# A change to a kernel

A Trainium2 kernel in raw Bass. Each change is traced through the code before it is run; then its result is given, and at the end why.

## The inputs

From the reference program:

~~~python
kernel_name = 'mk_macaron_d1_jaxref_r4_6ec191'
_drawn_inputs = setup_inputs
def setup_inputs(seed: int=0):
    np.random.seed(seed)
    _w = jnp.asarray
    def _L0_attn_setup():
        import jax, jax.numpy as jnp
        import numpy as np
        import math
        D_MODEL = 256
        NUM_HEADS = 16
        HEAD_DIM = D_MODEL // NUM_HEADS
        key = jax.random.key(seed)
        k_x, k_qkv, k_o = jax.random.split(key, 3)
        B, S = (2, 512)
        x = jax.random.normal(k_x, (B, S, D_MODEL), dtype=jnp.float32)
        sigma_qkv = math.sqrt(2.0 / (D_MODEL + 3 * D_MODEL))
        w_qkv = jax.random.truncated_normal(k_qkv, -3.0, 3.0, (3 * D_MODEL, D_MODEL), dtype=jnp.float32) * sigma_qkv
        sigma_o = math.sqrt(2.0 / (D_MODEL + D_MODEL))
        w_out = jax.random.truncated_normal(k_o, -3.0, 3.0, (D_MODEL, D_MODEL), dtype=jnp.float32) * sigma_o
        return {'x': x, 'w_qkv': w_qkv, 'w_out': w_out}
    _L0_attn_in = _L0_attn_setup()
    def _L0_ffn_setup():
        import jax, jax.numpy as jnp
        import numpy as np
        K = 2
        key = jax.random.key(seed)
        ks = jax.random.split(key, 9)
        B, S, D, O, E = (4, 256, 256, 256, 8)
        sc = 0.02
        return {'x': jax.random.normal(ks[0], (B, S, D), dtype=jnp.float32), 'gate_w': jax.random.normal(ks[1], (D, E), dtype=jnp.float32) * sc, 'gate_b': jax.random.normal(ks[2], (E,), dtype=jnp.float32) * sc, 'w1': jax.random.normal(ks[3], (E, D, O), dtype=jnp.float32) * sc, 'b1': jax.random.normal(ks[4], (E, O), dtype=jnp.float32) * sc, 'w2': jax.random.normal(ks[5], (E, O, O), dtype=jnp.float32) * sc, 'b2': jax.random.normal(ks[6], (E, O), dtype=jnp.float32) * sc, 'w3': jax.random.normal(ks[7], (E, O, O), dtype=jnp.float32) * sc, 'b3': jax.random.normal(ks[8], (E, O), dtype=jnp.float32) * sc}
    _L0_ffn_in = _L0_ffn_setup()
    _d = {'L0_attn_x': _L0_attn_in['x'], 'L0_attn_w_qkv': _L0_attn_in['w_qkv'], 'L0_attn_w_out': _L0_attn_in['w_out'], 'L0_ffn_gate_w': _L0_ffn_in['gate_w'], 'L0_ffn_gate_b': _L0_ffn_in['gate_b'], 'L0_ffn_w1': _L0_ffn_in['w1'], 'L0_ffn_b1': _L0_ffn_in['b1'], 'L0_ffn_w2': _L0_ffn_in['w2'], 'L0_ffn_b2': _L0_ffn_in['b2'], 'L0_ffn_w3': _L0_ffn_in['w3'], 'L0_ffn_b3': _L0_ffn_in['b3']}
    _x0 = _d['L0_attn_x']
    _d['L0_attn_x'] = jax.random.normal(jax.random.fold_in(jax.random.key(seed), 1), (1, 4096, 256), dtype=_x0.dtype)
    del _x0
    return _d
def setup_inputs(seed=0):
    import zlib
    import numpy as np
    out = dict(_drawn_inputs(seed))
    spreads = {}
    factors = {'L0_ffn_gate_w': 8.0,
     'L0_ffn_gate_b': 8.0,
     'L0_ffn_w1': 8.0,
     'L0_ffn_b1': 8.0,
     'L0_ffn_w2': 8.0,
     'L0_ffn_b2': 8.0,
     'L0_ffn_w3': 8.0,
     'L0_ffn_b3': 8.0}
    for name, (base, spread) in spreads.items():
        noise = np.random.default_rng([zlib.crc32(name.encode()), seed]).standard_normal(out[name].shape)
        drawn = base * np.exp(spread * noise) if base else spread * noise
        out[name] = jnp.asarray(drawn.astype(out[name].dtype))
    for name, factor in factors.items():
        out[name] = (out[name] * factor).astype(out[name].dtype)
    return out
~~~

## The kernel

This version passes the check below. Parts that the changes do not touch are left out, as marked.

~~~python
from contextlib import ExitStack
import concourse.bass as bass
from concourse import mybir
F32 = mybir.dt.float32
BF16 = mybir.dt.bfloat16
U32 = mybir.dt.uint32
I32 = mybir.dt.int32
ALU = mybir.AluOpType
ACT = mybir.ActivationFunctionType
AX_X = mybir.AxisListType.X
REDUCE = bass.bass_isa.ReduceOp
P = 128
S = 4096
D = 256
NT = S // P
KD = D // P
H = 16
HD = D // H
E = 8
# ... lines 20 to 22 left out
NEG = -3.0e38
TILE = 256
# ... lines 25 to 36 left out
QB = 512
NJ = S // QB
TPJ = QB // P
K_PARTS = (3, 2, 1)
QK_ROWS = sum(K_PARTS) * HD
# ... lines 42 to 58 stand in the diff
CHUNKS = [(ob, sc) for sc in range(NJ) for ob in (0, KD)] + [(ob, sc) for ob in (1, KD + 1) for sc in range(NJ)]
EARLY_CHUNKS = 2 * NJ
NEXT_CHUNKS = 6
ROUTE = ["logits", "col_max", "shifted", "col_sum", "inv_sum", "probs"]
# ... lines 63 to 70 left out
ROUTED = {name: n + 1 for n, name in enumerate(ROUTE)}
STAGES = [(0, 0)] + [s for j in range(N_TILES + LAYERS) for s in ((j - 1, 2), (j, 1), (j + 1, 0))
                     if 0 <= s[0] < N_TILES]
STAGED = {s: n + 1 for n, s in enumerate(STAGES)}
def hots_by_vector(b):
# ... lines 76 to 81 stand in the diff
        yield "begin_chunk", begun
        begun += 1
        if begun - ended > 1:
            yield "end_chunk", ended
# ... lines 86 to 132 stand in the diff
    def wait_ge(self, sem, value):
        if value > self.had.get(sem.name, 0):
            self.eng.wait_ge(sem, value)
            self.had[sem.name] = value
class Signals:
    def __init__(self, nc, ctx):
        def one(name):
            return ctx.enter_context(nc.semaphore(name))
        def many(name, count):
            return [one(f"{name}{i}") for i in range(count)]
        self.const = one("constants")
# ... lines 144 to 151 left out
        self.tr, self.feat = many("transposed", 3), many("feat_copied", 3)
# ... lines 153 to 161 left out
        self.weighted, self.v_part = many("weighted", 2), many("v_partial", 2)
        self.v_tr, self.v_rows, self.v_mm, self.v_half = (many("v_tr", 2), many("v_rows", 2), many("v_mm", 2),
                                                          many("v_half", 2))
        self.combined, self.x_added = many("combined", 2), many("x_added", 2)
        self.proj, self.part1, self.rest1 = one("proj_mm"), one("part1"), one("rest1")
        self.part2, self.part3 = one("part2"), one("part3")
# ... lines 168 to 178 stand in the diff
    with ExitStack() as ctx:
        sig = Signals(nc, ctx)
        def sb(name, shape, dt=F32):
            return ctx.enter_context(nc.sbuf_tensor(name, shape, dt))
        x_res = sb("x_res", [P, NT, D])
        rows = sb("rows", [P, NT, ROW])
        feat = sb("feat", [P, KD, S])
        phase = sb("phase", [P, E * LAYERS * WROW])
        work = sb("work", [P, WORK])
        ident = sb("ident", [P, P])
        ident_bf = sb("ident_bf", [P, P], BF16)
        stats = sb("stats", [P, NT, 6])
        mean_var = sb("mean_var", [P, NT, 2])
        rstd = sb("rstd", [P, 2, NT])
        w_qkv_sb = sb("w_qkv_sb", [P, KD, 3 * D])
# ... lines 194 to 203 stand in the diff
        carry = sb("carry", [P, E, NT])
        lo_ids = sb("lo_ids", [P, P], BF16)
# ... lines 206 to 208 left out
        tile_steps = sb("tile_steps", [P, S // TILE])
# ... lines 210 to 219 left out
        probs = fcarve(NT * E).rearrange("p (i e) -> p i e", e=E)
# ... lines 221 to 239 left out
        def carve(n):
            wat[0] += n
            assert wat[0] <= WORK
            return work[:, wat[0] - n:wat[0]]
# ... lines 244 to 250 left out
        w_pick = carve(2 * TS * E).rearrange("p (b u e) -> p b u e", b=2, u=TS)
        w_col = carve(2 * TS).rearrange("p (b u) -> p b u", b=2)
        hot_lo = work[:, 0:HOT_RING * P // 2].bitcast(BF16).rearrange("p (b s) -> p b s", b=HOT_RING)
        hot_hi = work[:, HOT_RING * P // 2:HOT_RING * (P + N_SUB) // 2].bitcast(BF16).rearrange(
            "p (b s) -> p b s", b=HOT_RING)
        def bf(ap):
# ... lines 257 to 269 stand in the diff
        at_v += SPLIT_BF * 3 * QB // 2
        split_f = phase[:, at_v:at_v + SPLIT_F * QB].rearrange("p (b s) -> p b s", b=SPLIT_F)
        heads = rows[:, :, 0:D]
# ... lines 273 to 281 stand in the diff
        @block.gpsimd
        def _(eng):
            need = Waits(eng)
            def const(ins):
                ins.then_inc(sig.const, 1)
                n_const[0] += 1
            def after():
                need.wait_ge(sig.const, n_const[0])
            def triangle(t, value, op, fill):
                after()
                const(eng.memset(t, value))
                after()
                const(eng.affine_select(out=t, in_=t, compare_op=op, fill=fill, base=0, pattern=[[-1, P]],
# ... lines 295 to 301 stand in the diff
            after()
            const(eng.memset(zeros_bf[:, :], 0.0))
            zeros_at[0] = n_const[0]
            after()
            const(eng.memset(carry[:, :, :], 1.0))
            after()
# ... lines 308 to 322 left out
            after()
            const(eng.tensor_copy(token_code_bits[:, :], work[:, NT:2 * NT]))
            iota(tile_steps, [[TILE, S // TILE]])
            iota(tile_ids, [[1, N_TILES]])
            iota(tile_col, [[0, 1]], mult=1)
            iota(expert_ids, [[1, E]])
# ... lines 329 to 334 stand in the diff
                need.wait_ge(sig.routed[f], ROUTED["col_max"])
                eng.partition_all_reduce(pe_col(1), pe_col(0), P, REDUCE.max).then_inc(sig.reduced[f], 1)
                need.wait_ge(sig.routed[f], ROUTED["col_sum"])
                eng.partition_all_reduce(pe_col(3), pe_col(2), P, REDUCE.add).then_inc(sig.reduced[f], 1)
                for c in range(TOP):
                    need.wait_ge(sig.routed[f], ROUTED[f"digit_lo{c}"])
                    for i in range(0, NT, 3):
                        b = c * NT + i
                        if f == 1:
                            need.wait_ge(sig.pv, PV_ALL)
                        need.wait_ge(sig.inverse[f], b - HOT_RING + 1)
                        eng.tensor_scalar(hot_hi[:, b % HOT_RING], hi_ids[:, :], small[:, 5 + 3 * c, i:i + 1],
                                          token_code[:, i:i + 1], ALU.is_equal, ALU.mult).then_inc(sig.hot_g[f], 1)
# ... lines 348 to 370 left out
            def attention():
                need.wait_ge(sig.staged[0], len(STAGES))
                eng.memset(v_aug[:, :, :, HD:VW], 1.0).then_inc(sig.ones, 1)
# ... lines 374 to 376 left out
                for b in range(2):
                    need.wait_ge(sig.ones, 1 + b)
                    eng.memset(stack[QK_ROWS:QK_ROWS + M_PARTS, b, 1, :], 1.0).then_inc(sig.ones, 1)
                need.wait_ge(sig.ones, 3)
                eng.memset(maxima, NEG).then_inc(sig.ones, 1)
                for n in range(EARLY_CHUNKS):
                    part3(n)
                for what, n in attention_steps():
# ... lines 385 to 395 stand in the diff
                        lo = (t - TPJ * j) * P
                        if lo >= 0:
                            need.wait_ge(sig.exp, n + 1)
                            eng.affine_select(
                                out=p_ring[:, n % P_RING, lo:lo + P], in_=p_ring[:, n % P_RING, lo:lo + P],
                                compare_op=ALU.is_ge, fill=0.0, base=0, pattern=[[1, P]], channel_multiplier=-1,
                            ).then_inc(sig.causal, 1)
# ... lines 403 to 408 left out
        def _(eng):
# ... lines 410 to 412 left out
            def load_experts(f):
                if f == 1:
                    need.wait_ge(sig.pv, PV_ALL)
# ... lines 416 to 433 left out
            def load_stack(h):
                last = EARLY_CHUNKS if h < H // KD else len(CHUNKS)
# ... lines 436 to 441 left out
                need.wait_ge(sig.scores_t, PER_HEAD * (h - 1))
                r = 0
                for part, count in enumerate(K_PARTS):
                    q_rows = parts_dram[0, part, h * HD:(h + 1) * HD, :].unsqueeze(0).to_broadcast([count, HD, S])
                    k_rows = parts_dram[1, 0:count, h * HD:(h + 1) * HD, :]
                    for c, src in enumerate((q_rows, k_rows)):
                        eng.dma_start(stack[r * HD:(r + count) * HD, h % 2, c, :], src).then_inc(sig.stack[h % 2], 16)
# ... lines 449 to 457 left out
            for what, n in attention_steps():
                if what == "end_chunk":
# ... lines 460 to 465 stand in the diff
                need.wait_ge(sig.x_added[1], (g + 1) * GRP // 2)
                eng.dma_start(out_rows[:, g * GRP:(g + 1) * GRP, :],
# ... lines 468 to 471 left out
        def _(eng):
# ... lines 473 to 477 left out
            need.wait_ge(sig.const, zeros_at[0])
# ... lines 479 to 485 left out
            def copy_feat(n, g):
# ... lines 487 to 490 left out
                for i0 in range(g * GRP, (g + 1) * GRP, 4):
                    for k in range(KD):
                        m = i0 // 4 * KD + k
                        need.wait_ge(sig.tr[n], 4 * (m + 1))
                        eng.activation(feat[:, k, i0 * P:(i0 + 4) * P], bank[k][:, :],
                                       ACT.Copy).then_inc(sig.feat[n], 1)
# ... lines 497 to 516 left out
            def tiles(f):
# ... lines 518 to 520 left out
                for n in range(N_TILES + LAYERS):
# ... lines 522 to 528 left out
                    if j < N_TILES:
                        need.wait_ge(sig.xt[f], 4 * (j + 1))
                        need.wait_ge(sig.layer[f][0], j - 1)
                        eng.activation(acts[:, 0, j % 2].rearrange("p k s -> p (k s)"), bank[0][:, :],
                                       ACT.Copy).then_inc(sig.xt_copy[f], 1)
                        need.wait_ge(sig.w_tr[f], TS * (j + 1))
                        need.wait_ge(sig.weighted[f], KD * (j - W_RING + 1))
                        eng.activation(w_row[:, j % W_RING], bank[1][:, 0:TILE], ACT.Copy).then_inc(sig.w_row[f], 1)
# ... lines 537 to 544 left out
            def part1(n, bk):
# ... lines 546 to 549 left out
                eng.activation(split_bf[:, b, 0], bank[bk][:, :], ACT.Copy).then_inc(sig.part1, 1)
            def part2(n):
                need.wait_ge(sig.rest1, n + 1)
                eng.activation(split_bf[:, n % SPLIT_BF, 1], split_f[:, n % SPLIT_F], ACT.Copy).then_inc(sig.part2, 1)
            def project(g):
                for i in range(g * GRP, (g + 1) * GRP):
                    need.wait_ge(sig.v_proj, KD * (i + 1))
                    need.wait_ge(sig.staged[0], len(STAGES))
                    eng.activation(v_aug[:, i, :, 0:HD], bank[6 + i % 2][:, 0:D].rearrange("p (h d) -> p h d", h=H),
                                   ACT.Copy).then_inc(sig.v_copy, 1)
# ... lines 560 to 563 left out
            def attention():
                part2(EARLY_CHUNKS - 1)
                for what, n in attention_steps():
                    if what == "begin_chunk":
# ... lines 568 to 599 stand in the diff
                    eng.activation(feat[:, k, 4 * n * P:4 * (n + 1) * P], bank[H_BANKS[m % len(H_BANKS)]][:, :],
                                   ACT.Copy).then_inc(sig.heads_copy, 1)
            def attended(g):
                for n in range(2 * g, 2 * g + 2):
                    if n == 0:
# ... lines 605 to 611 stand in the diff
            layer_norm(1, nothing, project)
            attention()
# ... lines 614 to 617 left out
        def _(eng):
            need = Waits(eng)
            def transpose_rows(n, g):
                need.wait_ge(sig.const, n_const[0])
                for i0 in range(g * GRP, (g + 1) * GRP, 4):
                    for k in range(KD):
                        m = i0 // 4 * KD + k
                        need.wait_ge(sig.feat[n], m - 1)
# ... lines 626 to 628 left out
                        if n == 2:
                            need.wait_ge(sig.exp, ITEMS)
                        for i in range(i0, i0 + 4):
                            need.wait_ge(sig.normed[n], i + 1)
                            eng.transpose(bank[k][:, (i - i0) * P:(i - i0 + 1) * P], rows[:, i, k * P:(k + 1) * P],
                                          ident[:, :]).then_inc(sig.tr[n], 1)
# ... lines 635 to 671 left out
            def layer(f, j, l):
                if not 0 <= j < N_TILES:
                    return
                b, bk = j % 2, 2 + l
# ... lines 676 to 686 left out
                for m in range(KD):
                    for k in range(KD):
                        mm = eng.matmul(bank[bk][:, m * TILE:(m + 1) * TILE],
# ... lines 690 to 706 left out
            def tiles(f):
# ... lines 708 to 717 left out
                for m in range(KD):
                    eng.transpose(bank[5][0:N_TILES, m * P:(m + 1) * P], v_part[:, m, :],
                                  ident[:, :]).then_inc(sig.v_tr[f], 1)
# ... lines 721 to 724 left out
            def combine(f, g):
                need.wait_ge(sig.v_half[f], 1)
                need.wait_ge(sig.chosen_copy[f], NT // 4)
                for i0 in range(g * GRP, (g + 1) * GRP, 2):
                    bk = 4 + i0 // 2 % 2
# ... lines 730 to 739 left out
            def project(g):
                need.wait_ge(sig.attw, 32)
                need.wait_ge(sig.feat[1], 2 * KD * (g + 1))
                need.wait_ge(sig.routed[0], ROUTED["code"])
                for i in range(g * GRP, (g + 1) * GRP):
                    need.wait_ge(sig.v_copy, i - 1)
                    for k in range(KD):
                        eng.matmul(bank[6 + i % 2][:, 0:D], feat[:, k, i * P:(i + 1) * P], w_qkv_sb[:, k, 2 * D:3 * D],
                                   start=(k == 0), stop=(k == KD - 1)).then_inc(sig.v_proj, 1)
                for n in range(4 * g, 4 * (g + 1)):
                    need.wait_ge(sig.rest1, n - 1)
# ... lines 751 to 815 stand in the diff
                        need.wait_ge(sig.exp, n - len(S_BANKS) + 1)
                        eng.matmul(bank[S_BANKS[n % len(S_BANKS)]][:, lo:QB],
# ... lines 818 to 839 stand in the diff
                    for i in range(4 * n, 4 * n + 4):
                        eng.transpose(bank[H_BANKS[m % len(H_BANKS)]][:, (i - 4 * n) * P:(i - 4 * n + 1) * P],
                                      rows[:, i, k * P:(k + 1) * P], ident[:, :]).then_inc(sig.heads_tr, 1)
            def attended(g):
                for n in range(2 * g, 2 * g + 2):
# ... lines 845 to 848 left out
                    for i2 in range(4 * n, 4 * n + 4, 2):
                        need.wait_ge(sig.heads_copy, KD * (n + 1))
                        need.wait_ge(sig.acc, len(UNITS))
                        need.wait_ge(sig.attended, i2 // 2 - 1)
                        bk = 4 + i2 // 2 % 2
                        for i in (i2, i2 + 1):
                            for k in range(KD):
# ... lines 856 to 862 stand in the diff
            layer_norm(1, lambda g: combine(0, g), project)
            attention()
# ... lines 865 to 870 left out
        def _(eng):
            need = Waits(eng)
            def statistics(n, g):
# ... lines 874 to 887 left out
                eng.tensor_scalar(rstd[:, 0, a:b], mean_var[:, a:b, 1], EPS, None, ALU.add).then_inc(sig.eps[n], 1)
            def normalise(n, g):
                a, b = g * GRP, (g + 1) * GRP
                need.wait_ge(sig.sqrt[n], g + 1)
                eng.reciprocal(rstd[:, 0, a:b], rstd[:, 1, a:b]).then_inc(sig.rstd[n], 1)
# ... lines 893 to 914 left out
            def route(f):
                done = [0]
# ... lines 917 to 941 left out
                step("probs", eng.tensor_tensor(probs[:, :, :], probs[:, :, :], bc(pe_col(4), 1, PNE), ALU.mult))
# ... lines 943 to 996 left out
                for c in range(TOP):
                    slot, hi, lo = small[:, 4 + 3 * c, :], small[:, 5 + 3 * c, :], small[:, 6 + 3 * c, :]
# ... lines 999 to 1095 left out
            def tiles(f):
# ... lines 1097 to 1110 left out
                eng.tensor_scalar(v_half[0:E, :], bank[6][0:E, 0:D], 0.5, None, ALU.mult).then_inc(sig.v_half[f], 1)
            def add_pair(i2, bk, signal):
                eng.tensor_tensor(x_res[:, i2:i2 + 2, :], x_res[:, i2:i2 + 2, :],
                                  bank[bk][:, :].rearrange("p (a d) -> p a d", a=2), ALU.add).then_inc(signal, 1)
# ... lines 1115 to 1131 left out
            def attention():
                rest1(EARLY_CHUNKS - 1, 2 + (EARLY_CHUNKS - 1) % 2)
                for what, n in attention_steps():
# ... lines 1135 to 1174 stand in the diff
            layer_norm(1, lambda g: combine(0, g), project)
            attention()
            layer_norm(2, attended, nothing)
            route(1)
# ... lines 1179 to 1202 stand in the diff
    from concourse.bass_utils import run_bass_kernel_spmd
    given = {name: np.asarray(a) for name, a in inputs.items()}
    arrays = {
        "x": given["L0_attn_x"].reshape(S, D),
# ... lines 1207 to 1220 left out
~~~

## The check

Each version is built for the chip and then run in the instruction-level simulator with its race detector on. The run must end, and the outputs must be finite and agree with the reference within bounds. A version can fail by a data race, a semaphore race, a deadlock, NaN or inf, wrong values, a read of memory that it has not written, or a refusal by the build. The simulator fills memory that was never written with NaN and refuses most reads of bytes that still belong to an earlier tile.

## Change 1, to the kernel above

~~~diff
--- before.py
+++ after.py
@@ -42,17 +42,21 @@
 M_PARTS = 2
 VW = HD + 1
 S_BANKS = (0, 1, 2)
-A_BANKS = (3, 4, 7)
+A_PAIRS = (3, 6)
 H_BANKS = (3, 6, 7)
-ACC_BANK, MO_BANK = 5, 6
+ACC_BANK = 5
 WORK = 10368
-P_RING = 8
+P_RING = 14
 SPLIT_BF, SPLIT_F = 3, 2
-LEAD = 40
-CHUNK_EVERY = 4
-MAX_ROW_AFTER = 5
+LEAD = 40 * QB
+MAX_RING = 4
+PV_LAG, FINISH_LAG = 4, 3
 UNITS = [(h, j) for h in range(H) for j in range(NJ)]
-A_ITEMS = [(h, j, i, c) for h, j in UNITS for i in range(TPJ) for c in range(j + 1)]
+WIDE = 2 * QB
+DIAGONAL = -1
+A_ITEMS = [(h, j, i, k) for h, j in UNITS for i in (DIAGONAL, *range(TPJ))
+           for k in range(-(-(QB * j + P * i) // WIDE) if i >= 0 else 1)]
+SLOTS = 1 + -(-(S - P) // WIDE)
 B_ITEMS = [(h, j, t) for h, j in UNITS for t in range(TPJ * (j + 1))]
 ITEMS = len(B_ITEMS)
 PER_HEAD = ITEMS // H
@@ -76,6 +80,18 @@
     return sum(1 + (x % NT % 3 != 0) for x in range(b + 1))
 def hots_by_gpsimd(b):
     return sum(x % NT % 3 == 0 for x in range(b + 1))
+def keys_of(j, i, k):
+    if i == DIAGONAL:
+        return 0, QB
+    lo = k * WIDE
+    return lo, min(QB * j + P * i, lo + WIDE)
+def pv_batches(j):
+    groups, at, batches = j + 1, 0, []
+    while groups:
+        count = 1 if groups % 2 else 2
+        batches.append((TPJ * at, TPJ * count))
+        at, groups = at + count, groups - count
+    return batches
 def attention_steps():
     begun, ended = EARLY_CHUNKS, EARLY_CHUNKS
     for _ in range(NEXT_CHUNKS):
@@ -86,47 +102,42 @@
             ended += 1
     yield "end_chunk", ended
     ended += 1
-    due, unfinished, u = {}, [], 0
-    for n in range(ITEMS + LEAD):
-        if n % CHUNK_EVERY == 0 and begun < len(CHUNKS):
-            yield "begin_chunk", begun
-            begun += 1
-        if n % CHUNK_EVERY == 2 and ended < begun:
-            yield "end_chunk", ended
-            ended += 1
-        if n == LEAD:
+    a, a_done, b_done, u, later = 0, 0, 0, 0, []
+    for n in range(ITEMS):
+        if n == 0:
             yield "load_stack", 1
-        if n < ITEMS:
-            yield "scores", n
-            _, j, i, c = A_ITEMS[n]
-            if i == TPJ - 1 and c == j:
+        while a < len(A_ITEMS) and a_done < b_done + LEAD:
+            h, j, i, k = A_ITEMS[a]
+            yield "scores", a
+            lo, hi = keys_of(j, i, k)
+            a_done += hi - lo
+            a += 1
+            if a == len(A_ITEMS) or A_ITEMS[a][:2] != (h, j):
                 yield "unit_max", u
-                due[n + MAX_ROW_AFTER] = u
+                yield "max_row", u
                 u += 1
-        if n in due:
-            yield "max_row", due[n]
-        b = n - LEAD
-        if b < 0:
-            continue
-        h, j, t = B_ITEMS[b]
+            if n == 0 and begun < len(CHUNKS):
+                if begun > ended:
+                    yield "end_chunk", ended
+                    ended += 1
+                yield "begin_chunk", begun
+                begun += 1
+            elif ended < begun:
+                yield "end_chunk", ended
+                ended += 1
+        h, j, t = B_ITEMS[n]
         if j == 2 and t == 0 and 1 <= h < H - 1:
             yield "load_stack", h + 1
-        yield "probs", b
-        group = b - b % TPJ
-        if b % TPJ == 1 and group:
-            yield "pv_first", group - TPJ
-        if b % TPJ == 2 and unfinished:
-            yield "finish", unfinished.pop()
-        if b % TPJ == 3 and group:
-            yield "pv_last", group - TPJ
-            h, j, t0 = B_ITEMS[group - TPJ]
-            if t0 == TPJ * j:
-                unfinished.append(h * NJ + j)
-    if unfinished:
-        yield "finish", unfinished.pop()
-    yield "pv_first", ITEMS - TPJ
-    yield "pv_last", ITEMS - TPJ
-    yield "finish", len(UNITS) - 1
+        yield "probs", n
+        b_done += QB - max(t - TPJ * j, 0) * P
+        for t0, count in pv_batches(j):
+            if t == t0 + count - 1:
+                later.append((n + PV_LAG, "pv", n - count + 1))
+                if t == TPJ * (j + 1) - 1:
+                    later.append((n + PV_LAG, "acc", h * NJ + j))
+                    later.append((n + PV_LAG + FINISH_LAG, "finish", h * NJ + j))
+        while later and (later[0][0] <= n or n == ITEMS - 1):
+            yield later.pop(0)[1:]
 class Waits:
     def __init__(self, eng):
         self.eng, self.had = eng, {}
@@ -168,11 +179,11 @@
         self.parts_stored = many("parts_stored", SPLIT_BF)
         self.v_proj, self.v_copy, self.ones = one("v_proj_mm"), one("v_copied"), one("ones_set")
         self.stack = many("stack_loaded", 2)
-        self.scores, self.max_part, self.neg_max = one("scores"), one("max_part"), one("neg_max")
-        self.max_parts, self.max_tr, self.max_row = one("max_parts"), one("max_tr"), one("max_row")
+        self.pair_full, self.pair_done = one("pair_full"), one("pair_done")
+        self.neg_max, self.max_parts = one("neg_max"), one("max_parts")
+        self.max_stored, self.max_row = many("max_stored", MAX_RING), many("max_row", MAX_RING)
         self.scores_t, self.exp, self.causal = one("scores_t"), one("exp"), one("causal_zeros")
-        self.pv, self.acc, self.acc_tr = one("pv"), one("acc_copied"), one("acc_tr")
-        self.head_sum, self.recip, self.head = one("head_sum"), one("recip"), one("head_out")
+        self.pv, self.acc, self.recip = one("pv"), one("acc_copied"), one("recip")
         self.heads_tr, self.heads_copy = one("heads_tr"), one("heads_copied")
         self.out_mm, self.attended = one("out_mm"), one("x_attended")
 def macaron_block(nc, x_in, w_qkv_t, w_out_t, gate_w, gate_b, w1, w2, w3, bias_cols, out):
@@ -194,10 +205,18 @@
         w_out_sb = sb("w_out_sb", [P, KD, D])
         gate_w_sb = sb("gate_w_sb", [P, KD, E])
         gate_b_sb = sb("gate_b_sb", [P, E])
-        bank = [ctx.enter_context(nc.psum_tensor(f"bank{i}", [P, 512], F32)) for i in range(8)]
+        bank, pair = {}, {}
+        for i in range(8):
+            if i in A_PAIRS:
+                pair[i] = ctx.enter_context(nc.psum_tensor(f"pair{i}", [P, WIDE], F32))
+                bank[i], bank[i + 1] = pair[i][:, 0:QB], pair[i][:, QB:WIDE]
+            elif i not in bank:
+                bank[i] = ctx.enter_context(nc.psum_tensor(f"bank{i}", [P, QB], F32))
         table = [nc.dram_tensor(f"token_table{f}", (S + 1, ROW), F32).ap() for f in range(2)]
         parts_dram = nc.dram_tensor("qk_parts", (2, 3, D, S), BF16).ap()
-        mask_s = sb("mask_s", [P, P])
+        max_dram = nc.dram_tensor("max_rows", (MAX_RING, M_PARTS, TPJ, P), BF16).ap()
+        mask_bf = sb("mask_bf", [P, P], BF16)
+        sum_groups = sb("sum_groups", [P, VW])
         before = sb("before", [P, P], BF16)
         ones_bf = sb("ones_bf", [P, P], BF16)
         zeros_bf = sb("zeros_bf", [P, QB], BF16)
@@ -257,13 +276,12 @@
             return ap.bitcast(BF16)
         wat[0] = 0
         stack = bf(carve(2 * 2 * S // 2)).rearrange("p (b c s) -> p b c s", b=2, c=2)
-        maxima = carve(2 * NJ * TPJ * (NJ + 1)).rearrange("p (b j i c) -> p b j i c", b=2, j=NJ, i=TPJ)
-        neg_max = carve(4 * TPJ).rearrange("p (b i) -> p b i", b=4)
-        max_parts = bf(carve(4 * TPJ * M_PARTS // 2)).rearrange("p (b i m) -> p b i m", b=4, i=TPJ)
+        maxima = carve(2 * NJ * TPJ * SLOTS).rearrange("p (b j i c) -> p b j i c", b=2, j=NJ, i=TPJ)
+        neg_max = carve(MAX_RING * TPJ).rearrange("p (b i) -> p b i", b=MAX_RING)
+        max_parts = bf(carve(MAX_RING * TPJ * M_PARTS // 2)).rearrange("p (b m i) -> p b m i", b=MAX_RING, m=M_PARTS)
         recip = carve(2 * TPJ).rearrange("p (b i) -> p b i", b=2)
-        p_ring = feat[:, 0, :].rearrange("p (r s) -> p r s", r=P_RING)
-        acc_sb = feat[:, 1, 0:2 * QB].rearrange("p (b s) -> p b s", b=2)
-        head_sum = feat[:, 1, 2 * QB:2 * QB + 2 * TPJ * VW].rearrange("p (b i w) -> p b i w", b=2, i=TPJ)
+        acc_sb = carve(2 * QB).rearrange("p (b s) -> p b s", b=2)
+        p_ring = feat[:, :, :].rearrange("p k s -> p (k s)")[:, 0:P_RING * QB].rearrange("p (r s) -> p r s", r=P_RING)
         v_aug = phase[:, 0:NT * H * VW].rearrange("p (i h w) -> p i h w", i=NT, h=H)
         at_v = NT * H * VW
         split_bf = bf(phase[:, at_v:at_v + SPLIT_BF * 3 * QB // 2]).rearrange("p (b t s) -> p b t s", b=SPLIT_BF, t=3)
@@ -273,9 +291,10 @@
         def bc(ap, axis, shape):
             return ap.unsqueeze(axis).to_broadcast(shape)
         PNE = [P, NT, E]
-        PV_ALL = 1 + TPJ * H + sum(
-            1 for h, j, t in B_ITEMS for half in range(2)
-            if max((t - TPJ * j) * P, half * QB // 2) < (half + 1) * QB // 2)
+        PV_ALL = 1 + ITEMS // TPJ
+        scores_place, finish_place, PAIRS_ALL = pair_places()
+        last_score = last_scores()
+        pv_at = pv_places()
         n_const = [0]
         zeros_at = [0]
         block = ctx.enter_context(nc.Block())
@@ -295,7 +314,7 @@
                                         channel_multiplier=1))
             triangle(ident[:, :], 0.0, ALU.not_equal, 1.0)
             triangle(ident_bf[:, :], 0.0, ALU.not_equal, 1.0)
-            triangle(mask_s[:, :], 0.0, ALU.is_ge, NEG)
+            triangle(mask_bf[:, :], 0.0, ALU.is_ge, NEG)
             triangle(before[:, :], 0.0, ALU.is_ge, 1.0)
             after()
             const(eng.memset(ones_bf[:, :], 1.0))
@@ -329,6 +348,11 @@
             iota(expert_rank, [[-1, E]], base=E)
             after()
             const(eng.memset(ones_e[:, :], 1.0))
+            after()
+            const(eng.tensor_tensor(sum_groups[:, :], ident[:, 0:VW], ident[:, 32:32 + VW], ALU.add))
+            for c in range(2, TPJ):
+                after()
+                const(eng.tensor_tensor(sum_groups[:, :], sum_groups[:, :], ident[:, 32 * c:32 * c + VW], ALU.add))
             def pe_col(n):
                 return per_expert[:, n, :]
             def route(f):
@@ -385,11 +409,12 @@
                     if what == "end_chunk":
                         part3(n)
                     elif what == "unit_max":
+                        b = n % MAX_RING
                         need.wait_ge(sig.neg_max, n + 1)
-                        need.wait_ge(sig.max_tr, TPJ * (n - 3))
-                        eng.tensor_copy(max_parts[:, n % 4, :, 0], neg_max[:, n % 4, :]).then_inc(sig.max_parts, 1)
+                        need.wait_ge(sig.max_stored[b], 16 * (n // MAX_RING))
+                        eng.tensor_copy(max_parts[:, b, 0], neg_max[:, b, :]).then_inc(sig.max_parts, 1)
                         need.wait_ge(sig.max_parts, 2 * n + 1)
-                        eng.tensor_tensor(max_parts[:, n % 4, :, 1], neg_max[:, n % 4, :], max_parts[:, n % 4, :, 0],
+                        eng.tensor_tensor(max_parts[:, b, 1], neg_max[:, b, :], max_parts[:, b, 0],
                                           ALU.subtract).then_inc(sig.max_parts, 1)
                     elif what == "probs":
                         h, j, t = B_ITEMS[n]
@@ -460,6 +485,17 @@
                     store_parts(n)
                 elif what == "load_stack":
                     load_stack(n)
+                elif what == "max_row":
+                    h, j = UNITS[n]
+                    b = n % MAX_RING
+                    need.wait_ge(sig.max_parts, 2 * (n + 1))
+                    eng.dma_start(max_dram[b].rearrange("m i p -> p (m i)"),
+                                  max_parts[:, b].rearrange("p m i -> p (m i)"), allow_slow_non_contiguous=True).then_inc(sig.max_stored[b], 16)
+                    need.wait_ge(sig.max_stored[b], 16 * (n // MAX_RING + 1))
+                    need.wait_ge(sig.ones, 3)
+                    need.wait_ge(sig.scores_t, PER_HEAD * (h - 1))
+                    eng.dma_start(stack[QK_ROWS:QK_ROWS + M_PARTS, h % 2, 0, j * QB:(j + 1) * QB],
+                                  max_dram[b].rearrange("m i p -> m (i p)")).then_inc(sig.max_row[b], 16)
             load_experts(1)
             store_table(1)
             for g in range(GROUPS):
@@ -568,32 +604,23 @@
                         part1(n, S_BANKS[n % len(S_BANKS)])
                     elif what == "end_chunk":
                         part2(n)
-                    elif what == "max_row":
-                        h, j = UNITS[n]
-                        need.wait_ge(sig.max_tr, TPJ * (n + 1))
-                        need.wait_ge(sig.scores_t, PER_HEAD * (h - 1))
-                        eng.activation(stack[QK_ROWS:QK_ROWS + M_PARTS, h % 2, 0, j * QB:(j + 1) * QB],
-                                       bank[MO_BANK][QK_ROWS:QK_ROWS + M_PARTS, :],
-                                       ACT.Copy).then_inc(sig.max_row, 1)
                     elif what == "probs":
                         h, j, t = B_ITEMS[n]
                         bk = S_BANKS[n % len(S_BANKS)]
                         lo = max(t - TPJ * j, 0) * P
                         need.wait_ge(sig.scores_t, n + 1)
-                        need.wait_ge(sig.pv, pv_at[n - P_RING] if n >= P_RING else 0)
+                        need.wait_ge(sig.pv, pv_at[n - P_RING] + 1 if n >= P_RING else 0)
                         need.wait_ge(sig.proj, KD * len(CHUNKS))
                         eng.activation(p_ring[:, n % P_RING, lo:QB], bank[bk][:, lo:QB], ACT.Exp,
                                        scale=HD ** -0.5).then_inc(sig.exp, 1)
-                    elif what == "pv_last":
-                        h, j, t0 = B_ITEMS[n]
-                        if t0 == TPJ * j:
-                            u = h * NJ + j
-                            need.wait_ge(sig.pv, pv_at[n + TPJ - 1])
-                            need.wait_ge(sig.acc_tr, TPJ * (u - 1))
-                            eng.activation(acc_sb[:, u % 2, :], bank[ACC_BANK][:, :], ACT.Copy).then_inc(sig.acc, 1)
+                    elif what == "acc":
+                        h, j = UNITS[n]
+                        need.wait_ge(sig.pv, pv_at[unit_end(h, j)])
+                        need.wait_ge(sig.pair_full, finish_place[n - 2] + 1 if n >= 2 else 0)
+                        eng.activation(acc_sb[:, n % 2, :], bank[ACC_BANK][:, :], ACT.Copy).then_inc(sig.acc, 1)
             def copy_heads(n):
                 need.wait_ge(sig.pv, PV_ALL)
-                need.wait_ge(sig.acc_tr, TPJ * len(UNITS))
+                need.wait_ge(sig.pair_full, PAIRS_ALL)
                 for k in range(KD):
                     m = n * KD + k
                     need.wait_ge(sig.heads_tr, 4 * (m + 1))
@@ -605,7 +632,6 @@
                         copy_heads(0)
                     if n + 1 < NT // 4:
                         copy_heads(n + 1)
-            pv_at = pv_places()
             layer_norm(0, nothing, nothing)
             route(0)
             tiles(0)
@@ -751,65 +777,63 @@
                     need.wait_ge(sig.relu_a[0], KD * N_TILES)
                     need.wait_ge(sig.relu_v[0], KD * N_TILES)
                     chunk(n, 2 + n % 2)
-            def pv(n0, half):
+            def pv(n0, count):
                 h, j, t0 = B_ITEMS[n0]
-                u = h * NJ + j
-                first = t0 == 0
-                zero_start = first and j == 0
-                if first:
-                    need.wait_ge(sig.acc, u)
-                if zero_start and half == 0:
+                if t0 == 0:
+                    need.wait_ge(sig.acc, h * NJ + j)
+                if j == 0:
                     for c in range(TPJ):
                         eng.matmul(bank[ACC_BANK][32 * c:32 * c + VW, :], zeros_bf[:, 0:VW], zeros_bf[:, :],
-                                   start=True, stop=False).then_inc(sig.pv, 1)
-                need.wait_ge(sig.v_copy, NT)
+                                   start=True, stop=False)
                 need.wait_ge(sig.ones, 4)
-                for c in range(TPJ):
-                    t, n = t0 + c, n0 + c
-                    lo, hi = max((t - TPJ * j) * P, half * QB // 2), (half + 1) * QB // 2
+                for t in range(t0, t0 + count):
+                    c, n = t % TPJ, n0 + t - t0
+                    lo = max(t - TPJ * j, 0) * P
                     if t >= TPJ * j:
-                        need.wait_ge(sig.causal, TPJ * u + t - TPJ * j + 1)
+                        need.wait_ge(sig.causal, TPJ * (h * NJ + j) + t - TPJ * j + 1)
                     else:
                         need.wait_ge(sig.exp, n + 1)
-                    if lo >= hi:
-                        continue
-                    eng.matmul(bank[ACC_BANK][32 * c:32 * c + VW, lo:hi], v_aug[:, t, h, :],
-                               p_ring[:, n % P_RING, lo:hi], start=(first and not zero_start and half == 0),
-                               stop=(t0 == TPJ * j and half == 1)).then_inc(sig.pv, 1)
+                    mm = eng.matmul(bank[ACC_BANK][32 * c:32 * c + VW, lo:QB], v_aug[:, t, h, :],
+                                    p_ring[:, n % P_RING, lo:QB], start=(t < TPJ and j > 0), stop=(t >= TPJ * j))
+                    if c == TPJ - 1:
+                        mm.then_inc(sig.pv, 1)
             def attention():
                 need.wait_ge(sig.v_copy, NT)
                 need.wait_ge(sig.x_added[0], NT // 2)
                 eng.matmul(bank[ACC_BANK][:, :], zeros_bf[:, 0:P], zeros_bf[:, :], start=True,
                            stop=True).then_inc(sig.pv, 1)
-                max_rows = finished = 0
                 for what, n in attention_steps():
                     if what == "begin_chunk":
                         need.wait_ge(sig.feat[1], KD * NT // 4)
                         need.wait_ge(sig.rest1, n - len(S_BANKS) + 1 if n > EARLY_CHUNKS + 1 else EARLY_CHUNKS)
                         chunk(n, S_BANKS[n % len(S_BANKS)])
                     elif what == "scores":
-                        h, j, i, c = A_ITEMS[n]
-                        w = QB if c < j else (i + 1) * P
-                        q0 = (TPJ * j + i) * P
+                        h, j, i, k = A_ITEMS[n]
+                        lo, hi = keys_of(j, i, k)
+                        place = scores_place[n]
+                        out = pair[A_PAIRS[place % 2]]
                         need.wait_ge(sig.stack[h % 2], 96 * (h // 2 + 1))
-                        need.wait_ge(sig.max_part, max_part_at[n - len(A_BANKS)] if n >= len(A_BANKS) else 0)
+                        need.wait_ge(sig.pair_done, place - 1)
                         need.wait_ge(sig.rest1, EARLY_CHUNKS)
-                        eng.matmul(bank[A_BANKS[n % len(A_BANKS)]][:, 0:w], stack[0:QK_ROWS, h % 2, 0, q0:q0 + P],
-                                   stack[0:QK_ROWS, h % 2, 1, c * QB:c * QB + w], start=True,
-                                   stop=True).then_inc(sig.scores, 1)
-                    elif what == "max_row":
-                        need.wait_ge(sig.max_parts, 2 * (n + 1))
-                        need.wait_ge(sig.max_row, max_rows)
-                        need.wait_ge(sig.head_sum, finished)
-                        for i in range(TPJ):
-                            eng.matmul(bank[MO_BANK][QK_ROWS:QK_ROWS + M_PARTS, i * P:(i + 1) * P],
-                                       max_parts[:, n % 4, i, :], ident_bf[:, :], start=True,
-                                       stop=True).then_inc(sig.max_tr, 1)
-                        max_rows += 1
+                        if i == DIAGONAL:
+                            eng.matmul(out[:, 0:QB], ident_bf[:, :], bc(mask_bf[:, :], 1, [P, TPJ, P]),
+                                       start=True, stop=False)
+                            for i in range(TPJ):
+                                q0 = (TPJ * j + i) * P
+                                mm = eng.matmul(out[:, i * P:(i + 1) * P], stack[0:QK_ROWS, h % 2, 0, q0:q0 + P],
+                                                stack[0:QK_ROWS, h % 2, 1, q0:q0 + P], start=False,
+                                                stop=(i == TPJ - 1))
+                        else:
+                            q0 = (TPJ * j + i) * P
+                            for k0 in range(lo, hi, QB):
+                                k1 = min(k0 + QB, hi)
+                                mm = eng.matmul(out[:, k0 - lo:k1 - lo], stack[0:QK_ROWS, h % 2, 0, q0:q0 + P],
+                                                stack[0:QK_ROWS, h % 2, 1, k0:k1], start=True, stop=True)
+                        mm.then_inc(sig.pair_full, 1)
                     elif what == "probs":
                         h, j, t = B_ITEMS[n]
                         lo = max(t - TPJ * j, 0) * P
-                        need.wait_ge(sig.max_row, h * NJ + j + 1)
+                        need.wait_ge(sig.max_row[(h * NJ + j) % MAX_RING], 16 * ((h * NJ + j) // MAX_RING + 1))
                         need.wait_ge(sig.stack[h % 2], 96 * (h // 2 + 1))
                         need.wait_ge(sig.ones, 4)
                         need.wait_ge(sig.rest1, len(CHUNKS))
@@ -818,22 +842,19 @@
                                    stack[0:QK_ROWS + M_PARTS, h % 2, 1, t * P:(t + 1) * P],
                                    stack[0:QK_ROWS + M_PARTS, h % 2, 0, j * QB + lo:(j + 1) * QB], start=True,
                                    stop=True).then_inc(sig.scores_t, 1)
-                    elif what == "pv_first":
-                        pv(n, 0)
-                    elif what == "pv_last":
-                        pv(n, 1)
+                    elif what == "pv":
+                        h, j, t0 = B_ITEMS[n]
+                        pv(n, dict(pv_batches(j))[t0])
                     elif what == "finish":
+                        place = finish_place[n]
                         need.wait_ge(sig.acc, n + 1)
-                        need.wait_ge(sig.max_row, max_rows)
-                        need.wait_ge(sig.head_sum, finished)
+                        need.wait_ge(sig.pair_done, place - 1)
                         for i in range(TPJ):
-                            eng.transpose(bank[MO_BANK][:, i * P:(i + 1) * P], acc_sb[:, n % 2, i * P:(i + 1) * P],
-                                          ident[:, :]).then_inc(sig.acc_tr, 1)
-                        finished += 1
+                            mm = eng.matmul(pair[A_PAIRS[place % 2]][:, 32 * i:32 * i + VW],
+                                            acc_sb[:, n % 2, i * P:(i + 1) * P], sum_groups[:, :], start=True, stop=True)
+                        mm.then_inc(sig.pair_full, 1)
             def transpose_heads(n):
-                need.wait_ge(sig.head, len(UNITS))
-                need.wait_ge(sig.head_sum, len(UNITS))
-                need.wait_ge(sig.max_part, max_part_at[ITEMS - 1])
+                need.wait_ge(sig.pair_done, PAIRS_ALL)
                 for k in range(KD):
                     m = n * KD + k
                     need.wait_ge(sig.heads_copy, m - len(H_BANKS) + 1)
@@ -856,7 +877,6 @@
                                 eng.matmul(bank[bk][:, (i - i2) * D:(i - i2 + 1) * D], feat[:, k, i * P:(i + 1) * P],
                                            w_out_sb[:, k, :], start=(k == 0),
                                            stop=(k == KD - 1)).then_inc(sig.out_mm, 1)
-            max_part_at = max_part_places()
             layer_norm(0, nothing, lambda g: gate(0, g))
             route(0)
             tiles(0)
@@ -1135,40 +1155,33 @@
                     if what == "end_chunk":
                         rest1(n, S_BANKS[n % len(S_BANKS)])
                     elif what == "scores":
-                        h, j, i, c = A_ITEMS[n]
-                        bk = A_BANKS[n % len(A_BANKS)]
-                        w = QB if c < j else (i + 1) * P
-                        full = w if c < j else w - P
-                        need.wait_ge(sig.scores, n + 1)
+                        h, j, i, k = A_ITEMS[n]
+                        lo, hi = keys_of(j, i, k)
+                        place = scores_place[n]
+                        scores = pair[A_PAIRS[place % 2]]
+                        need.wait_ge(sig.pair_full, place + 1)
                         need.wait_ge(sig.ones, 4)
-                        need.wait_ge(sig.neg_max, (h - 2) * NJ + j + 1)
-                        if full:
-                            k = c if c < j else NJ
-                            eng.tensor_reduce(maxima[:, h % 2, j, i, k:k + 1], bank[bk][:, 0:full], AX_X,
-                                              ALU.max).then_inc(sig.max_part, 1)
-                        if c == j:
-                            eng.tensor_tensor_reduce(
-                                bank[bk][:, w - P:w], bank[bk][:, w - P:w], mask_s[:, :], 1.0, NEG, ALU.add, ALU.max,
-                                maxima[:, h % 2, j, i, c:c + 1]).then_inc(sig.max_part, 1)
+                        if i == DIAGONAL:
+                            eng.tensor_reduce(maxima[:, h % 2, j, :, 0], scores[:, 0:QB].rearrange(
+                                "p (i s) -> p i s", i=TPJ), AX_X, ALU.max).then_inc(sig.pair_done, 1)
+                        else:
+                            eng.tensor_reduce(maxima[:, h % 2, j, i, k + 1:k + 2], scores[:, 0:hi - lo], AX_X,
+                                              ALU.max).then_inc(sig.pair_done, 1)
                     elif what == "unit_max":
                         h, j = UNITS[n]
-                        need.wait_ge(sig.max_part, max_part_at[PER_HEAD * h + sum(TPJ * (x + 1) for x in range(j + 1)) - 1])
-                        need.wait_ge(sig.max_parts, 2 * (n - 3))
-                        eng.tensor_reduce(neg_max[:, n % 4, :], maxima[:, h % 2, j], AX_X, ALU.max,
+                        need.wait_ge(sig.pair_done, scores_place[last_score[n]] + 1)
+                        need.wait_ge(sig.max_parts, 2 * (n - MAX_RING + 1))
+                        eng.tensor_reduce(neg_max[:, n % MAX_RING, :], maxima[:, h % 2, j], AX_X, ALU.max,
                                           negate=True).then_inc(sig.neg_max, 1)
                     elif what == "finish":
                         h, j = UNITS[n]
-                        o = bank[MO_BANK][:, :].rearrange("p (i c w) -> p i w c", i=TPJ, c=TPJ)
-                        need.wait_ge(sig.acc_tr, TPJ * (n + 1))
-                        need.wait_ge(sig.head, n - 1)
-                        eng.tensor_reduce(head_sum[:, n % 2], o[:, :, 0:VW, :], AX_X, ALU.add).then_inc(sig.head_sum, 1)
-                        need.wait_ge(sig.head_sum, n + 1)
-                        eng.reciprocal(recip[:, n % 2, :], head_sum[:, n % 2, :, HD]).then_inc(sig.recip, 1)
+                        place = finish_place[n]
+                        sums = pair[A_PAIRS[place % 2]][:, 0:32 * TPJ].rearrange("p (i w) -> p i w", i=TPJ)
+                        need.wait_ge(sig.pair_full, place + 1)
+                        eng.reciprocal(recip[:, n % 2, :], sums[:, :, HD]).then_inc(sig.recip, 1)
                         need.wait_ge(sig.recip, n + 1)
-                        eng.tensor_tensor(heads[:, TPJ * j:TPJ * (j + 1), h * HD:(h + 1) * HD],
-                                          head_sum[:, n % 2, :, 0:HD], bc(recip[:, n % 2, :], 2, [P, TPJ, HD]),
-                                          ALU.mult).then_inc(sig.head, 1)
-            max_part_at = max_part_places()
+                        eng.tensor_tensor(heads[:, TPJ * j:TPJ * (j + 1), h * HD:(h + 1) * HD], sums[:, :, 0:HD],
+                                          bc(recip[:, n % 2, :], 2, [P, TPJ, HD]), ALU.mult).then_inc(sig.pair_done, 1)
             layer_norm(0, nothing, nothing)
             route(0)
             tiles(0)
@@ -1179,24 +1192,25 @@
             tiles(1)
             for g in range(GROUPS):
                 combine(1, g)
+def pair_places():
+    scores, finish, places = {}, {}, 0
+    for what, n in attention_steps():
+        if what == "scores":
+            scores[n] = places
+            places += 1
+        elif what == "finish":
+            finish[n] = places
+            places += 1
+    return scores, finish, places
+def last_scores():
+    last = {}
+    for n, (h, j, i, k) in enumerate(A_ITEMS):
+        last[h * NJ + j] = n
+    return last
+def unit_end(h, j):
+    return PER_HEAD * h + TPJ * (j + 1) * (j + 2) // 2 - 1
 def pv_places():
-    at, n_pv = {}, 1
-    for n0 in range(0, ITEMS, TPJ):
-        h, j, t0 = B_ITEMS[n0]
-        if t0 == 0 and j == 0:
-            n_pv += TPJ
-        for half in range(2):
-            for c in range(TPJ):
-                if max((t0 + c - TPJ * j) * P, half * QB // 2) < (half + 1) * QB // 2:
-                    n_pv += 1
-                    at[n0 + c] = n_pv
-    return at
-def max_part_places():
-    at, done = [], 0
-    for h, j, i, c in A_ITEMS:
-        done += (c < j or i > 0) + (c == j)
-        at.append(done)
-    return at
+    return {n: n // TPJ + 1 for n in range(ITEMS)}
 def kernel(**inputs):
     import numpy as np
     import concourse.bacc as bacc
~~~

### Trace

1. The diff, hunk by hunk.
 - Constants: `A_PAIRS = (3, 6)` gives two-bank PSUM tensors on banks 3-4 and 6-7. ACC_BANK is 5, MO_BANK goes, P_RING is 14, LEAD is 20480 columns, MAX_RING is 4. A_ITEMS gains a diagonal item per unit.
 - `attention_steps` is rewritten; `keys_of` and `pv_batches` are new.
 - Signals: `pair_full`/`pair_done` replace scores, max_part, acc_tr, head_sum and head; `max_stored` and `max_row` are lists.
 - Buffers: `pair`, `max_dram`, `mask_bf`, `sum_groups`; `acc_sb` moves to work; p_ring spans feat.
 - GpSimd: sum_groups constants and max_parts layout. Sync: DRAM bounce of the max rows.
 - ScalarE: `probs`, `acc`, `copy_heads`. TensorE: `pv`, scores, finish. VectorE: reductions and finish. The place helpers change.

2. PSUM allocation. The loop meets i=0,1,2 as banks, i=3 as a pair (3,4), i=4 already in `bank`, 5 a bank, 6 a pair (6,7), and 7 is present. Eight banks in order, 16 KiB per partition. `bank[4]` is now an AP, and `bank[4][:, :]` slices it again, which is legal. `bank[bk][:, :].rearrange("p (a d) -> p a d", a=2)` still sees 512 columns.

3. Space in work. stack takes 2*2*4096/2 = 8192 words. SLOTS = 1 + ceil(3968/1024) = 5; maxima takes 2*8*4*5 = 320, neg_max 16, max_parts 4*4*2/2 = 16, recip 8, acc_sb 1024. The sum is 9576, below 10368. p_ring needs 14*512 = 7168 of feat's 8192. In SBUF, mask_s (512 B) becomes mask_bf (256 B) and sum_groups adds 68 B, so the allocation shrinks.

4. Does maxima have a slot that nobody writes? j=0: i=0 gives ceil(0/1024)=0 items and i=1..3 one each. Slots never written hold NEG from `eng.memset(maxima, NEG)`, waited by `need.wait_ge(sig.ones, 4)`. At j=7, i=3: 3968 keys, k=0..3, slots 1..4. Heads h and h+2 overwrite the same slots of the same j, so leftovers do not differ. Does the write for h+2 meet the earlier read? Both run on VectorE; the removed line `need.wait_ge(sig.neg_max, (h - 2) * NJ + j + 1)` gave that order. What is left is transitive: the scores for h+2 wait on pair_full, whose matmul waits `sig.stack[h % 2]`, whose load waits `sig.scores_t >= PER_HEAD*(h+1)`, so head h's probs are complete; those waited `max_row`, hence max_parts, hence neg_max of head h. The order holds.

5. Diagonal scores. `eng.matmul(out[:, 0:QB], ident_bf, bc(mask_bf, 1, [P, TPJ, P]), start=True, stop=False)` writes the mask over 512 columns, then four accumulations with start=False add each 128-column block. By the Trainium skill's PSUM page the first clears the bank's bits and sets its columns, so the rest add. Mask orientation: it is out = mask, with the same triangle (partition >= column kept, else NEG) as mask_s. NEG = -3e38 in bf16 is finite (maximum near 3.39e38). Identity times mask: the products with zero are 0, no inf. Adding a score rounds away. Are stack and ident both bf16? Yes. The [P,4,128] moving operand is 512 columns against a flat 512 output; both have 512 elements. The stationary stack rows are 96 in number, 0:QK_ROWS.

6. Wide items: k0 steps by 512 from lo, so each matmul stays in one bank of the pair. i=1, j=0: hi=128, one matmul to out[:,0:128]. VectorE reads `scores[:, 0:hi - lo]`, up to 1024 columns across two banks; the Trainium skill says TRN2 can read several banks with one instruction. Only written columns are read.

7. The pair ring. places counts scores and finish in common. TensorE waits `pair_done >= place - 1`, so place-2 is consumed. VectorE increments pair_done once per score and once per finish. Do VectorE and TensorE meet places in the same order? Both walk attention_steps. VectorE's `pair_full >= place+1` holds with in-order matmuls. Its increments are in order on one strict FIFO. First trip: place 0 waits -1, passes. Who held banks 3,4,6,7 before? `need.wait_ge(sig.rest1, EARLY_CHUNKS)` covers early chunks on 2,3; bank 6/7 projection is covered by `v_copy >= NT`, and banks 4,5 by `x_added[0] >= NT//2`.

8. Chunk steps. Six begin before the main loop, with ends interleaved; begun−ended stays at most 1 there and `ended` catches up. Then at n==0 the while loop begins and ends the rest. CHUNKS is 16+16=32, EARLY 16, NEXT 6, so 10 remain. LEAD 20480 with b_done=0: units of head 0 have columns 512 + sum(512j+128i) = 512+2048j+768. j=0..4 sums to 5*1280+2048*10 = 26880, so about four to five units run at n=0. A unit has 1+items: j=0: 4, j=1: i=0..3 of 512..896 gives 4+1=5, j=2: keys 1024,1152,1280,1408 gives 1+2+2+2=7+1=8, j=3: 2 each, 9. That is 26 items at least, and each step of n==0 begins while chunks remain: 10 begins take 10 items, then an end. All done within n=0.

9. Does head 0's score lead depend on later chunks? load_stack(0) and `last = EARLY_CHUNKS` for h < 8 show it does not. load_stack(1) is yielded at n=0 first. Head 1 scores wait on stack[1]; load_stack(1) waits scores_t 0. Head 2's stack is requested at head 1, j=2, t=0, waiting scores_t >= PER_HEAD (144). Lead: at that point B of head 1 has done units 0,1: columns per unit j are 2048j+1280, equal to B's 4j*512+1280. A head totals 8*1280+2048*28 = 67584. Head-1 remainder after j=0,1 is 67584−4608 = 62976, above 20480, so A has not reached head 2. No circular wait there.

10. max ring. Lead of units: the lead 20480 could span many small units: from the end of j=7 (15616) then j=0 (1280), j=1 (3328), j=2 (5376). Sync's max_row for unit n+... is ordered in its own queue. Sync waits `max_parts`, then stores, waits its store, then waits `scores_t >= PER_HEAD*(h-1)` and loads. Slot b store of unit n overwrites max_dram[b] still being loaded by unit n-4? The store overwrites max_dram[b] while unit n-4's load, `.then_inc(sig.max_row[b],16)`, may be outstanding: Sync never waits on max_row before the store. Is there an indirect order? Sync's next stores wait on their own completion but not on the load. max_parts for unit n follow neg_max n, which follow scores n; scores n are not gated by probs in any semaphore except pair ring through finish and the stack load, which waits only for the probs of head h-2, and TensorE's program order: probs of unit n-4 precede scores n only if A's lead has at most four units. At n=0, A issues units 0..3 (3 sums 4*1280+2048*6 = 17408 < 20480) and unit 4 too (26880). So unit 4 is issued entirely before any probs. Its store to max_dram[0] is ordered with unit 0's load by no semaphore: TensorE's first probs, which waits max_row[0], comes after unit 4's scores.

11. Testing step 10 for another closing chain. The max_stored waits in GpSimd cover only max_parts reuse: `max_stored[0] >= 16` for unit 4. That is the store's completion, not the load's. Between them, Sync issued units 1..3 stores, each waited by its own semaphore. The Trainium skill's DMA page says two DMAs through the same engine are not ordered, a later one's write may pass an earlier one's. The page does say an earlier descriptor has finished reading once a later one completes on the same engine, but only within one queue of one SDMA engine, and these DMAs may use different engine counts. Whether the race detector takes DMA-queue FIFO as order for a read followed by a write is not shown.

12. The same pair has a second effect: `max_row[0]` receives unit 0's +16 and unit 4's +16 with TensorE waiting 16 for unit 0. Two DMAs in flight on one semaphore: unit 4's early increments could meet the wait of 16 before unit 0 lands. That is the hazard named on the DMA page. Unit 4's load is issued after its store's wait, but no instruction has waited max_row[0] >= 16 by then. TensorE's wait comes in program order after unit 4's scores, and Sync reaches unit 4 without TensorE's wait. So an increment of unit 4 is unordered with the wait for 16.

13. Remaining places, briefly. p_ring: exp n waits `pv_at[n-14]+1`, where pv_at is group n//4+1, and the initial dummy gives 1, so value = group index + 2, correct. `acc` waits `pv_at[unit_end]` without the +1: unit 0: pv_at[3] = 1, met by the dummy alone. The real group brings pv to 2. ScalarE could copy ACC_BANK before the unit's last pv batch has finished: for unit 0 the exp order gives nothing, since pv matmuls wait causal afterwards. But pv_places does not count the dummy (n//4+1 is 1 for group 0, dummy 1 plus group gives 2), and nothing else closes it. TensorE writes bank 5 while ScalarE reads it, in the same bank and quadrants. This is certain to be unordered for every unit; unit 0 carries it at h=0, j=0.

14. Weighing. Three gaps stand: ACC_BANK read against the last pv group (step 13), the max_dram reuse (10), and max_row sharing (12). Step 13 is unordered for every unit and is a PSUM bank conflict. Step 12 arises earlier, during the lead at unit 4, before the first `acc`, and a checker of semaphores may name it first. Unit 4's max load is unordered with TensorE's wait, yet in time the accumulator copy runs several probs later. The forecast is a race; the data race has two independent sources, the semaphore race one.

Verdict before the run: it fails with a data race (chance of passing: 7 in 100).

### Result

The version failed with a data race.

~~~text
PsumBankConflict: PSUM bank conflict (core 0): Activation READ(bank5) and the earlier PE WRITE(bank5) both use PSUM bank 5, partitions 0-31, and nothing orders them: the earlier instruction is PE instruction #1239 and engine Activation is only synchronized with PE instructions through #1238.
Prior Instruction I-12137 :  PE Matmult out=[dt.float32@bank5_set:[[512, 17], [1, 512]]] in=[dt.bfloat16@zeros_bf_set:[[512, 128], [1, 512]], dt.bfloat16@zeros_bf_set:[[512, 128], [1, 17]]] start_tensor_calc=True stop_tensor_calc=False tile_size=(128, 32) tile_position=(0, 0) 
Current Instruction I-4217 : ACT Activation wait:S[pv]>=1 out=[dt.float32@work_set+8552:[[10368, 128], [1, 512]]] in=[dt.float32@bank5_set:[[512, 128], [1, 512]], 0, 1, 0] func=ActivationFunctionType.Copy  update:S[acc_copied]++1
~~~

## Trying a fix

Step 13 found this: unit 0's `acc` carries `S[pv]>=1`, met by the dummy; its `scores_t` wait reaches only #1238, before zeroing matmul #1239 on bank5. The wait needs `+ 1`, as `probs` already adds; patching there leaves `pv_places` and `probs` alone.

~~~diff
--- before.py
+++ after.py
@@ -616,5 +616,5 @@
                     elif what == "acc":
                         h, j = UNITS[n]
-                        need.wait_ge(sig.pv, pv_at[unit_end(h, j)])
+                        need.wait_ge(sig.pv, pv_at[unit_end(h, j)] + 1)
                         need.wait_ge(sig.pair_full, finish_place[n - 2] + 1 if n >= 2 else 0)
                         eng.activation(acc_sb[:, n % 2, :], bank[ACC_BANK][:, :], ACT.Copy).then_inc(sig.acc, 1)
~~~

Unit 0 now waits for 2 and the last unit for 577, which equals `PV_ALL`, so no count is unreachable. Steps 10 and 12 overstate the lead: item sizes stop unit 4 at 20992 columns, and its last score follows unit 0's `max_row` wait. Over any five consecutive units the columns before the last score exceed 20480, so slot reuse stays ordered. Later stages, not yet reached, are the remaining risk. Chance of passing: 88 in 100.

The patched version passed the check.

The run passes, and the patch cures the fault: each copy waits for its unit's last group. No overlap that was safe is given up, and `acc` and `probs` are the printed readers of `pv_at`, so nothing else needs mending. The patched version was not run on a chip. One correction: "its `scores_t` wait" is not in the `acc` step; it belongs to the earlier `probs` step on ScalarE.

## Why change 1 failed

The rule is code arithmetic plus the PSUM page of the Trainium skill: two engines may not touch one bank and quadrant at once. Before the change `pv_places()` started at `n_pv = 1`, so the dummy was in every value and the copy's wait covered the unit's last matmul; the new values count only the groups. A chip could be harmed (not run): the page measured `PSUM_COLLISION` for a TensorE write against a ScalarE read, and the copy could take unfinished sums.

The trace in hindsight. Step 13 decided it. Steps 10 and 12 and 14's "Three gaps stand" are false; step 11 misses the chain that orders the pair. Step 10: "A issues units 0..3 ... and unit 4 too", "issued entirely before any probs". At n==0 scoring stops inside unit 4. Unit 4's last item starts at 26496, so b_done must exceed 6016, past units 0 and 1 (4608). TensorE has by then waited `max_row[0]` for unit 0, and pair_full, neg_max and max_parts carry that order to Sync's unit 4 store. So step 12's "unordered with the wait for 16" is false too, since an increment ordered after the wait is safe, as are 14's "Step 12 arises earlier", "the accumulator copy runs several probs later" and "the data race has two independent sources": the first copy follows the `probs` of item 7, and unit 4's last score comes at item 15. The patched version keeps those lines and passes. Step 8's bound of 1 on begun minus ended holds only after each pass of the first loop: from the second pass on, the difference is 2 between the begin and the end that follows it, and nothing in the verdict rests on it.

To carry over. When a semaphore's count table is rewritten, add the increments that precede the first counted one (here a dummy matmul) and check every reader of the table; a `+ 1` at one reader and none at another is a reason to recount both.
